# A change to a kernel

A Trainium2 kernel in Tile for eight cores. Each change is traced through the code before it is run; then its result is given, and at the end why.

## The inputs

From the reference program:

~~~python
kernel_name = 'mk_recurrent_d2_jaxref_r8_7bb7ac'
~~~

The reference program's inputs, by name, type and shape, before any split over the cores:

~~~text
L0_attn_x: bfloat16 [2, 1024, 128]
L0_attn_Wqkv: bfloat16 [128, 384]
L0_attn_bqkv: bfloat16 [384]
L0_attn_Wproj: bfloat16 [128, 128]
L0_attn_bproj: bfloat16 [128]
L0_ffn_norm_gamma: bfloat16 [128]
L0_ffn_slot_norm_gamma: bfloat16 [128]
L0_ffn_slot_embeds: bfloat16 [8, 64, 128]
L0_ffn_w1: bfloat16 [8, 128, 512]
L0_ffn_b1: bfloat16 [8, 512]
L0_ffn_w2: bfloat16 [8, 512, 128]
L0_ffn_b2: bfloat16 [8, 128]
L1_attn_w_qkv: bfloat16 [384, 128]
L1_attn_b_qkv: bfloat16 [384]
L1_attn_w_out: bfloat16 [128, 128]
L1_attn_b_out: bfloat16 [128]
L1_ffn_wg: bfloat16 [128, 16]
L1_ffn_bg: bfloat16 [16]
L1_ffn_w1: bfloat16 [16, 128, 32]
L1_ffn_b1: bfloat16 [16, 32]
L1_ffn_w2: bfloat16 [16, 32, 128]
L1_ffn_b2: bfloat16 [16, 128]
L1_ffn_gamma: bfloat16 [128]
L1_ffn_beta: bfloat16 [128]
~~~

## The kernel

This version passes the check below. Parts that the changes do not touch are left out, as marked.

~~~python
import numpy as np
import ml_dtypes
from concourse import mybir
import concourse.bass as bass
F16 = mybir.dt.float16
F32 = mybir.dt.float32
BF = mybir.dt.bfloat16
AF = mybir.ActivationFunctionType
ALU = mybir.AluOpType
AX = mybir.AxisListType
SC = float(8 ** -0.5)
NEG = -1.0e30
RG = [list(range(8))]
MORD = [0, 1, 6, 7, 8, 2, 3, 4, 5]
def input_shard_spec():
    return {}
def _tables():
    T, Dh = 1024, 8
    inv = 1.0 / 10000.0 ** (np.arange(0, Dh, 2, dtype=np.float32) / Dh)
    ang = np.arange(T, dtype=np.float32)[:, None] * inv[None, :]
    cos, sin = np.cos(ang), np.sin(ang)
    f = np.arange(128)
    C = cos[:, (f % 8) // 2].T
    S = sin[:, (f % 8) // 2].T
# ... lines 25 to 32 left out
    for j in range(4):
# ... lines 34 to 38 left out
        for d in range(3):
            t = 0 if d < j else 1
            pen[t, MORD.index(6 + d)] = 0
            w[d, t] = 1
# ... lines 43 to 51 left out
        for t in range(2):
            me = j if t == 0 else 7 - j
            for r in range(4):
                for tt in range(2):
                    q = r if tt == 0 else 7 - r
                    pc[j, :, 88 + t * 8 + r * 2 + tt] = q < me
        pc[j, :, 104] = np.arange(128) % 8 + 1
    pc = pc.reshape(512, 112)
    L = np.zeros((32, 2, 4, 128), np.float32)
    R = np.zeros((32, 2, 4, 32), np.float32)
# ... lines 62 to 67 left out
    BIGM = -1.0e9
    for r in range(32):
        R[r, 0, :, r:] = BIGM
        R[r, 1, :, : (r if r else 32)] = BIGM
    mk = np.concatenate([L.reshape(32, 1024), R.reshape(32, 256)], axis=1)
    mk = np.tile(mk, (4, 1)).astype(ml_dtypes.bfloat16)
    g = np.zeros((128, 128 + 16), np.float32)
    for a in range(128):
        for c in range(128):
            g[a, c] = (a // 8) == (c // 8)
        if a % 8 == 0:
            g[a, 128 + a // 8] = 1
    tri = (np.arange(128)[:, None] < np.arange(128)[None, :]).astype(np.float16)
    return cs, pc, mk, g, tri
def kernel(tc, ins, outs):
    nc = tc.nc
    out = outs[0]
    cs_np, pc_np, mk_np, g_np, tri_np = _tables()
    d_cs = nc.inline_tensor(cs_np, name="tab_cs")
    d_pc = nc.inline_tensor(pc_np, name="tab_pc")
    d_mk = nc.inline_tensor(mk_np, name="tab_mk")
    d_g = nc.inline_tensor(g_np, name="tab_g")
    d_tri = nc.inline_tensor(tri_np, name="tab_tri")
    pid = nc.partition_id()
    b = pid // 4
    j = pid % 4
    def u_of(d):
        return 1 - (j + 3 - d) // 4
    from contextlib import ExitStack
    es = ExitStack()
    ET = mybir.EngineType
    with es:
        cp = es.enter_context(tc.sbuf_pool(name="const", bufs=1))
        wk = es.enter_context(tc.sbuf_pool(name="work", bufs=1))
        pp = es.enter_context(tc.sbuf_pool(name="pp", bufs=10))
        ps = es.enter_context(tc.psum_pool(name="ps", bufs=1))
        es.enter_context(tc.manual_schedule(engines={ET.PE, ET.DVE, ET.Activation}))
        def psB(shape, dt=F32, name="pB"):
            return ps.tile(shape, dt, name=name, tag="B", bufs=6)
        def psM(shape, dt=F32, name="pM"):
            return ps.tile(shape, dt, name=name, tag="M", bufs=1)
        x = ins["L0_attn_x"]
        xf = x[:, :, :].rearrange("b t d -> (b t) d")
        x_own = cp.tile([128, 2, 128], BF, name="x_own")
        nc.sync.dma_start(out=x_own[:, 0, :], in_=xf[bass.ds(b * 1024 + j * 128, 128), :])
        nc.sync.dma_start(out=x_own[:, 1, :], in_=xf[bass.ds(b * 1024 + 896 - j * 128, 128), :])
        W0 = cp.tile([128, 384], BF, name="W0")
        nc.scalar.dma_start(out=W0[:], in_=ins["L0_attn_Wqkv"][:, :])
        b0 = cp.tile([1, 384], BF, name="b0")
        nc.scalar.dma_start(out=b0[:], in_=ins["L0_attn_bqkv"][:].unsqueeze(0))
        se = cp.tile([128, 4, 128], BF, name="se")
        nc.scalar.dma_start(out=se[:], in_=ins["L0_ffn_slot_embeds"][:, :, :].rearrange("(c e) s d -> (e s) c d", e=2))
        pc = cp.tile([128, 112], F32, name="pc")
        nc.sync.dma_start(out=pc[:], in_=d_pc[bass.ds(j * 128, 128), :])
        cs = cp.tile([128, 512], F32, name="cs")
        nc.sync.dma_start(out=cs[:], in_=d_cs[bass.ds(j * 128, 128), :])
        gcol = cp.tile([128, 2], BF, name="gcol")
        nc.sync.dma_start(out=gcol[:, 0:1], in_=ins["L0_ffn_norm_gamma"][:].unsqueeze(1))
        nc.sync.dma_start(out=gcol[:, 1:2], in_=ins["L0_ffn_slot_norm_gamma"][:].unsqueeze(1))
        mk = cp.tile([128, 1280], BF, name="mk")
        nc.sync.dma_start(out=mk[:], in_=d_mk[:, :])
        w1s = cp.tile([128, 2, 512], BF, name="w1s")
        nc.sync.dma_start(out=w1s[:], in_=ins["L0_ffn_w1"][bass.ds(j * 2, 2), :, :].rearrange("e d h -> d e h"))
        b1r = cp.tile([1, 2, 512], BF, name="b1r")
        nc.sync.dma_start(out=b1r[:], in_=ins["L0_ffn_b1"][bass.ds(j * 2, 2), :].unsqueeze(0))
        w2s = cp.tile([128, 2, 4, 128], BF, name="w2s")
        nc.sync.dma_start(out=w2s[:], in_=ins["L0_ffn_w2"][bass.ds(j * 2, 2), :, :].rearrange("e (c p) d -> p e c d", p=128))
        b2r = cp.tile([1, 2, 128], BF, name="b2r")
        nc.sync.dma_start(out=b2r[:], in_=ins["L0_ffn_b2"][bass.ds(j * 2, 2), :].unsqueeze(0))
        Wp0 = cp.tile([128, 128], BF, name="Wp0")
        nc.sync.dma_start(out=Wp0[:], in_=ins["L0_attn_Wproj"][:, :])
        bp0 = cp.tile([1, 128], BF, name="bp0")
        nc.sync.dma_start(out=bp0[:], in_=ins["L0_attn_bproj"][:].unsqueeze(0))
        wq1 = cp.tile([128, 3, 128], BF, name="wq1")
        nc.sync.dma_start(out=wq1[:], in_=ins["L1_attn_w_qkv"][:, :].rearrange("(c p) d -> p c d", p=128))
        wo1 = cp.tile([128, 128], BF, name="wo1")
        nc.sync.dma_start(out=wo1[:], in_=ins["L1_attn_w_out"][:, :])
        b1q = cp.tile([1, 384], BF, name="b1q")
        nc.sync.dma_start(out=b1q[:], in_=ins["L1_attn_b_qkv"][:].unsqueeze(0))
        bo1 = cp.tile([1, 128], BF, name="bo1")
        nc.sync.dma_start(out=bo1[:], in_=ins["L1_attn_b_out"][:].unsqueeze(0))
        wg = cp.tile([128, 16], BF, name="wg")
        nc.sync.dma_start(out=wg[:], in_=ins["L1_ffn_wg"][:, :])
        bg = cp.tile([1, 16], BF, name="bg")
        nc.sync.dma_start(out=bg[:], in_=ins["L1_ffn_bg"][:].unsqueeze(0))
        fw1 = cp.tile([128, 16, 32], BF, name="fw1")
        nc.sync.dma_start(out=fw1[:], in_=ins["L1_ffn_w1"][:, :, :].rearrange("e d f -> d e f"))
        fb1 = cp.tile([128, 4], BF, name="fb1")
        nc.sync.dma_start(out=fb1[:], in_=ins["L1_ffn_b1"][:, :].rearrange("(c e) f -> (e f) c", e=4))
        fw2 = cp.tile([128, 4, 128], BF, name="fw2")
        nc.sync.dma_start(out=fw2[:], in_=ins["L1_ffn_w2"][:, :, :].rearrange("(c e) f d -> (e f) c d", e=4))
        fb2 = cp.tile([16, 128], BF, name="fb2")
        nc.sync.dma_start(out=fb2[:], in_=ins["L1_ffn_b2"][:, :])
        gb = cp.tile([128, 2, 128], BF, name="gb")
        nc.sync.dma_start(out=gb[:, 0, :], in_=ins["L1_ffn_gamma"][:].unsqueeze(0).to_broadcast([128, 128]))
        nc.sync.dma_start(out=gb[:, 1, :], in_=ins["L1_ffn_beta"][:].unsqueeze(0).to_broadcast([128, 128]))
        gsum = cp.tile([128, 144], F32, name="gsum")
        nc.sync.dma_start(out=gsum[:], in_=d_g[:, :])
        tri = cp.tile([128, 128], F16, name="tri")
        nc.sync.dma_start(out=tri[:], in_=d_tri[:, :])
        nhalf = cp.tile([128, 8], F32, name="nhalf")
        nc.vector.memset(nhalf[:], -0.5)
        one4 = cp.tile([128, 8], F32, name="one4")
        nc.vector.memset(one4[:], 1.0)
        I16 = cp.tile([128, 128], F16, name="I16")
        nc.vector.memset(I16[:], 0.0)
        nc.gpsimd.affine_select(out=I16[:], in_=I16[:], pattern=[[-1, 128]], compare_op=ALU.not_equal, fill=1.0, base=0, channel_multiplier=1)
        I32 = cp.tile([128, 128], F32, name="I32")
        nc.vector.memset(I32[:], 0.0)
        nc.gpsimd.affine_select(out=I32[:], in_=I32[:], pattern=[[-1, 128]], compare_op=ALU.not_equal, fill=1.0, base=0, channel_multiplier=1)
        warm = cp.tile([128, 8], F32, name="warm")
        nc.gpsimd.tensor_tensor(out=warm[:, 0:2], in0=one4[:, 0:2], in1=nhalf[:, 0:2], op=ALU.pow)
        nc.scalar.activation(warm[:, 4:6], one4[:, 0:2], AF.Exp)
        ones_bf = cp.tile([1, 256], BF, name="ones_bf")
        nc.vector.memset(ones_bf[:], 1.0)
        ones32 = cp.tile([128, 128], F32, name="ones32")
        nc.vector.memset(ones32[:], 1.0)
        ones16 = cp.tile([128, 128], F16, name="ones16")
        nc.vector.memset(ones16[:], 1.0)
        zrow = cp.tile([1, 288], F16, name="zrow")
        nc.vector.memset(zrow[:], 0.0)
        mpad = cp.tile([128, 4, 2, 128], F16, name="mpad")
        nc.vector.memset(mpad[:], 0.0)
        def swap_w(dst, src, eng):
            sv = src.rearrange("p (g two) -> p g two", two=2)
            dv = dst.rearrange("p (g two) -> p g two", two=2)
            eng.tensor_scalar(out=dv[:, :, 0], in0=sv[:, :, 1], scalar1=-1.0, scalar2=None, op0=ALU.mult)
            eng.tensor_copy(dv[:, :, 1], sv[:, :, 0])
        class QKV:
            pass
        def qkv_bias(br, brs, name):
            q = QKV()
            q.name, q.br, q.brs = name, br, brs
            q.pK = psB([128, 2, 256], name="pK" + name)
            q.pQ = psB([128, 2, 256], name="pQ" + name)
            q.pV = psB([128, 2, 128], name="pV" + name)
            for (pt, o) in ((q.pK, 128), (q.pQ, 0)):
                nc.tensor.matmul(pt[:, 0, :], lhsT=br[:, o:o + 128], rhs=ones_bf[:], start=True, stop=False)
                nc.tensor.matmul(pt[:, 1, :], lhsT=brs[:, o:o + 128], rhs=ones_bf[:], start=False, stop=False)
            for t in range(2):
                nc.tensor.matmul(q.pV[:, t, :], lhsT=ones_bf[:, 0:128], rhs=br[:, 256:384], start=(t == 0), stop=False)
            q.send = wk.tile([128, 2, 272], F16, name="send" + name)
            q.va = q.send[:, :, 128:272].rearrange("p t (h n) -> p t h n", n=9)
            nc.gpsimd.memset(q.va[:, :, :, 8:9], 1.0)
            return q
        def qkv_mm(q, xT, W, Ws):
            for t in range(2):
                nc.tensor.matmul(q.pV[:, t, :], lhsT=xT[:, t * 128:t * 128 + 128], rhs=W[:, 256:384], start=False, stop=(t == 1))
            for (pt, o) in ((q.pK, 128), (q.pQ, 0)):
                nc.tensor.matmul(pt[:, 0, :], lhsT=W[:, o:o + 128], rhs=xT[:], start=False, stop=False)
                nc.tensor.matmul(pt[:, 1, :], lhsT=Ws[:, o:o + 128], rhs=xT[:], start=False, stop=True)
        def v_evac(q):
            nc.scalar.activation(q.va[:, :, :, 0:8], q.pV[:].rearrange("p t (h n) -> p t h n", n=8), AF.Copy)
        def rope(pt, dst, name):
            t1 = wk.tile([128, 256], F32, name="ra" + name)
            t2 = wk.tile([128, 256], F32, name="rb" + name)
            nc.vector.tensor_tensor(out=t1[:], in0=pt[:, 0, :], in1=cs[:, 0:256], op=ALU.mult)
            nc.vector.tensor_tensor(out=t2[:], in0=pt[:, 1, :], in1=cs[:, 256:512], op=ALU.mult)
            nc.vector.tensor_tensor(out=dst, in0=t1[:].rearrange("p (t k) -> p t k", t=2),
                                    in1=t2[:].rearrange("p (t k) -> p t k", t=2), op=ALU.add)
        def q_side(q):
            q.Qr = wk.tile([128, 2, 128], F16, name="Qr" + q.name)
            rope(q.pQ, q.Qr[:], "q" + q.name)
            q.Qx = wk.tile([128, 2, 4, 128], F16, name="Qx" + q.name)
            for g in range(4):
                nc.vector.tensor_scalar(out=q.Qx[:, :, g, :], in0=q.Qr[:], scalar1=pc[:, 82 + g:83 + g], scalar2=None, op0=ALU.mult)
            q.Qd = wk.tile([128, 3, 4, 128], F16, name="Qd" + q.name)
            for d in range(3):
                nc.gpsimd.tensor_copy(q.Qd[:, d:d + 1, :, :], q.Qx[:, bass.ds(u_of(d), 1), :, :])
        def sc(s):
            return pc[:, 78 + 2 * s:79 + 2 * s], pc[:, 79 + 2 * s:80 + 2 * s]
        def k_own(q):
            q.Ks = [wk.tile([128, 9, 128], F16, name=f"Ks{s}{q.name}") for s in range(2)]
            for s in range(2):
                a, c = sc(s)
                nc.scalar.activation(q.Ks[s][:, 0:2, :], q.send[:, :, 0:128], AF.Identity, scale=a, bias=c)
        class KV:
            def __init__(self, q, recv):
                self.q, self.rv = q, recv[:].rearrange("p (r t) c -> p r t c", t=2)
                self.srcs = [recv[:, bass.ds(b * 8 + 2 * d + u_of(d) * 3, 1), :] for d in range(3)]
                q.Vs = wk.tile([128, 4, 144], F16, name="Vs" + q.name)
                q.Vd = wk.tile([128, 3, 2, 144], F16, name="Vd" + q.name)
            def kx(self, s):
                a, c = sc(s)
                nc.scalar.activation(self.q.Ks[s][:, 2:6, :], self.rv[:, bass.ds(b * 4, 4), 0, 0:128], AF.Identity, scale=a, bias=c)
            def kd(self, s):
                a, c = sc(s)
                for d in range(3):
                    nc.scalar.activation(self.q.Ks[s][:, 6 + d:7 + d, :], self.srcs[d][:, :, 0:128], AF.Identity, scale=a, bias=c)
            def vd(self):
                for d in range(3):
                    for t in range(2):
                        nc.gpsimd.tensor_scalar(out=self.q.Vd[:, d, t:t + 1, :], in0=self.srcs[d][:, :, 128:272], scalar1=pc[:, 72 + 2 * d + t:73 + 2 * d + t], scalar2=None, op0=ALU.mult)
            def vs(self):
                nc.scalar.activation(self.q.Vs[:], self.rv[:, bass.ds(b * 4, 4), 0, 128:272], AF.Copy)
        def rows(i):
            return slice(32 * i, 32 * i + 32)
        def mask_mms(bank, i, which, n):
            res = []
            for kb in range(4):
                res.append((bank[:, 0:128 * n].rearrange("p (s k) -> p s k", s=n)[:, :, 32 * kb:32 * kb + 32],
                            mk[rows(i), which * 512 + kb * 128: which * 512 + kb * 128 + 128],
                            mk[rows(i), 1024 + which * 128: 1024 + which * 128 + 32 * n].rearrange("p (s k) -> p s k", s=n)))
            return res
        def emit(groups):
            n = max(len(g) for g in groups) if groups else 0
            for k in range(n):
                for g in groups:
                    if k < len(g):
                        o, l, r = g[k]
                        nc.tensor.matmul(o, lhsT=l, rhs=r, start=(k == 0), stop=(k == len(g) - 1))
        class Attn:
            def __init__(self, q):
                self.q, self.name = q, q.name
                n = q.name
                self.O = ps.tile([128, 2, 16, 9], F32, name="O" + n, tag="O", bufs=1)
                nc.tensor.matmul(self.O[:].rearrange("p t h n -> p (t h n)"), lhsT=zrow[:, 0:128], rhs=zrow[:], start=True, stop=False)
                self.Qa = wk.tile([128, 2, 4, 128], F16, name="Qa" + n)
                self.Qad = wk.tile([128, 3, 4, 128], F16, name="Qad" + n)
                self.Ms = [wk.tile([128, 2, 4, 9], F32, name=f"M{s}{n}") for s in range(2)]
            def s_unit(self, kind, g, i):
                q = self.q
                s, hh = g // 2, g % 2
                Ks = q.Ks[s]
                bank = psB([128, 512], name="sb")
                if kind == "W":
                    mm = [(bank[:, 128 * (2 * h2 + t):128 * (2 * h2 + t) + 128], q.Qx[rows(i), t, 2 * s + h2, :], Ks[rows(i), t, :])
                          for h2 in range(2) for t in range(2)] + mask_mms(bank, i, 0, 4)
                    o, n = self.Ms[s][:, :, i, 0:2], 4
                elif kind == "X":
                    mm = [(bank[:], q.Qx[rows(i), 1, g, :], Ks[rows(i), 2:6, :])]
                    o, n = self.Ms[s][:, hh, i, 5:9], 4
                else:
                    mm = [(bank[:, 128 * d:128 * d + 128], q.Qd[rows(i), d, g, :], Ks[rows(i), 6 + d, :]) for d in range(3)]
                    o, n = self.Ms[s][:, hh, i, 2:5], 3
                def red():
                    iv = bank[:, 0:128 * n].rearrange("p (c k) -> p c k", c=n)
                    if kind == "W":
                        iv = bank[:].rearrange("p (a c k) -> p a c k", a=2, c=2)
                    nc.vector.tensor_reduce(out=o, in_=iv, op=ALU.max, axis=AX.X)
                return mm, red
            def combine_dve(self, g, i0, ni):
                s, hh = g // 2, g % 2
                mt = wk.tile([128, 2, 9 * ni], F32, name="mt" + self.name, tag=f"mt{ni}", bufs=2)
                nc.vector.tensor_tensor(out=mt[:], in0=self.Ms[s][:, hh, i0:i0 + ni].rearrange("p i c -> p (i c)").unsqueeze(1).to_broadcast([128, 2, 9 * ni]),
                                        in1=pc[:, 0:72].rearrange("p (t c) -> p t c", t=2)[:, :, 0:9 * ni], op=ALU.add)
                off = (16 if s == 0 else 0) + hh
                mo = mpad[:, g, :, :].rearrange("p t (i c) -> p t i c", c=32)[:, :, i0:i0 + ni, off]
                nc.vector.tensor_reduce(out=mo, in_=mt[:].rearrange("p t (i c) -> p t i c", c=9), op=ALU.max, axis=AX.X, negate=True)
            def combine_pe(self, g, i0, ni):
                pm = psB([128, 2, 128], name="pm")
                r = slice(32 * i0, 32 * (i0 + ni))
                nc.tensor.matmul(pm[:], lhsT=I16[:], rhs=self.q.Qx[:, :, g, :], start=True, stop=False)
                for t in range(2):
                    nc.tensor.matmul(pm[:, t, :], lhsT=mpad[:, g, t, :], rhs=I16[:], start=False, stop=(t == 1))
                nc.scalar.activation(self.Qa[r, :, g, :], pm[r], AF.Copy)
                for d in range(3):
                    nc.gpsimd.tensor_copy(self.Qad[r, d:d + 1, g, :], self.Qa[r, bass.ds(u_of(d), 1), g, :])
            def t_unit(self, kind, g, i):
                q = self.q
                s = g // 2
                Ks, Qa, Qad = q.Ks[s], self.Qa, self.Qad
                bank = psB([128, 512], name="tb")
                w = 512
                if kind == "X":
                    mm = [(bank[:, 128 * c:128 * c + 128], Ks[rows(i), 2 + c, :], Qa[rows(i), 1, g, :]) for c in range(4)]
                    pvs = [(128 * c, 2 + c, 4 * i + g) for c in range(4)]
                elif kind == "Y":
                    mm = [(bank[:, 128 * c:128 * c + 128], Ks[rows(i), c, :], Qa[rows(i), c, g, :]) for c in range(2)]
                    mm += [(bank[:, 256 + 128 * d:384 + 128 * d], Ks[rows(i), 6 + d, :], Qad[rows(i), d, g, :]) for d in range(2)]
                    mm += mask_mms(bank, i, 1, 2)
                    pvs = [(128 * c, sl, 4 * i + g) for c, sl in enumerate((0, 1, 6, 7))]
                else:
                    w = 256
                    mm = [(bank[:, 0:256], Ks[rows(i), 8, :], Qad[rows(i), 2, 2 * s:2 * s + 2, :])]
                    pvs = [(128 * h2, 8, 4 * i + 2 * s + h2) for h2 in range(2)]
                P = pp.tile([128, 512], F16, name="P")
                def ex():
                    nc.scalar.activation(P[:, 0:w], bank[:, 0:w], AF.Exp, scale=SC)
                def pv():
                    O = self.O
                    for col, slot, h in pvs:
                        if slot >= 6:
                            nc.tensor.matmul(O[:, :, h, :], lhsT=P[:, col:col + 128], rhs=q.Vd[:, slot - 6, :, 9 * h:9 * h + 9], start=False, stop=False)
                        else:
                            v = q.send[:, slot, 128 + 9 * h:137 + 9 * h] if slot < 2 else q.Vs[:, slot - 2, 9 * h:9 * h + 9]
                            nc.tensor.matmul(O[:, 0 if slot == 0 else 1, h, :], lhsT=P[:, col:col + 128], rhs=v, start=False, stop=False)
                return mm, ex, pv
            def pre(self, s, i0):
                us = [self.s_unit("W", 2 * s, i) for i in (i0, i0 + 1)]
                emit([u[0] for u in us])
                for u in us:
                    u[1]()
            def run(self, fill):
                S, T = [], []
                for g in range(4):
                    halves = [(0, 2), (2, 2)] if g in (0, 3) else [(0, 4)]
                    for i0 in (0, 2):
                        S.append(([("X", g, i0), ("X", g, i0 + 1)], None))
# ... lines 367 to 374 left out
                        T.append([("Y", g, i0), ("Y", g, i0 + 1)])
                    if g % 2 == 1:
                        T.append([("Z", g, 0), ("Z", g, 1)])
                        T.append([("Z", g, 2), ("Z", g, 3)])
                ready = {}
                pend_pe, pend_pv = [None, None], [[], []]
                si = step = 0
                def avail(u):
                    return all(ready.get((g, i), 10 ** 9) <= step for _, g, i in u)
                def pick(busy, limit):
                    res, n = [], 0
                    for u in list(T):
                        w = len(u) if u[0][0] != "Z" else 1
                        if n + w <= limit and avail(u) and u[0][2] not in busy:
                            T.remove(u)
                            res.append(u)
                            n += w
                    return res
                while si < len(S) or T or any(pend_pv):
                    groups, reds, exs, pvs = [], [], [], []
                    cb = None
                    busy = set()
                    if si < len(S):
                        us, cb = S[si]
                        si += 1
                        busy.add(us[0][2])
                        for u in us:
                            mm, red = self.s_unit(*u)
                            groups.append(mm)
                            reds.append(red)
                        ts = pick(busy, 2) or pick(set(), 2)
                    else:
                        ts = pick(set(), 2)
                        if ts:
                            ts += pick({ts[0][0][2]}, 2) or pick(set(), 2)
                    for us in ts:
                        for u in us:
                            mm, ex, pv = self.t_unit(*u)
                            groups.append(mm)
                            exs.append(ex)
                            pvs.append(pv)
                    emit(groups)
                    for f in reds:
                        f()
                    for f in exs:
                        f()
                    pend_pv.append(pvs)
                    for f in pend_pv.pop(0):
                        f()
                    pend_pe.append(cb)
                    c = pend_pe.pop(0)
                    if c:
                        self.combine_pe(*c)
                        for i in range(c[1], c[1] + c[2]):
                            ready[(c[0], i)] = step + 1
                    if cb:
                        self.combine_dve(*cb)
                    for f in fill.pop(step, []):
                        f()
                    step += 1
                for k in sorted(fill):
                    for f in fill[k]:
                        f()
                nc.tensor.matmul(self.O[:].rearrange("p t h n -> p (t h n)"), lhsT=zrow[:, 0:128], rhs=zrow[:], start=False, stop=True)
                return self.O
        def attn_out(O, Wp, bp, name):
            rl = wk.tile([128, 2, 16], F32, name="rl" + name)
            nc.vector.reciprocal(out=rl[:], in_=O[:, :, :, 8])
            on = wk.tile([128, 2, 16, 8], F16, name="on" + name)
            nc.vector.tensor_tensor(out=on[:].rearrange("p t h n -> p (t h) n"), in0=O[:, :, :, 0:8].rearrange("p t h n -> p (t h) n"),
                                    in1=rl[:].rearrange("p t h -> p (t h)").unsqueeze(2).to_broadcast([128, 32, 8]), op=ALU.mult)
            pt = psB([128, 2, 128], F16, name="pot")
            pso = psB([128, 2, 128], name="pso")
            for t in range(2):
                nc.tensor.matmul(pso[:, t, :], lhsT=ones_bf[:, 0:128], rhs=bp[:], start=(t == 0), stop=False)
            for t in range(2):
                nc.tensor.transpose(pt[:, t, :], on[:, t].rearrange("p h n -> p (h n)"), I16[:])
            oT = wk.tile([128, 2, 128], F16, name="oT" + name)
            nc.scalar.activation(oT[:], pt[:], AF.Copy)
            for t in range(2):
                nc.tensor.matmul(pso[:, t, :], lhsT=oT[:, t, :], rhs=Wp, start=False, stop=(t == 1))
            return pso
        def bn(src, name):
            st = wk.tile([128, 2, 6], F32, name="st" + name)
            mv = wk.tile([128, 2, 2], F32, name="mv" + name)
            for t in range(2):
                nc.vector.bn_stats(out=st[:, t, :], in_=src[:, t, :])
                nc.vector.bn_aggr(out=mv[:, t, :], in_=st[:, t, :])
            return mv
        def layer_norm_stats(src, name):
            mv = bn(src, name)
            ve = wk.tile([128, 2], F32, name="ve" + name)
            nc.vector.tensor_scalar(out=ve[:], in0=mv[:, :, 1], scalar1=1e-5, scalar2=None, op0=ALU.add)
            rs = wk.tile([128, 2], F32, name="rs" + name)
            nc.gpsimd.tensor_tensor(out=rs[:], in0=ve[:], in1=nhalf[:, 0:2], op=ALU.pow)
            return mv, rs
        def normalize(dst, src, mv, rs):
            for t in range(2):
                nc.vector.tensor_scalar(out=dst[:, t, :], in0=src[:, t, :], scalar1=mv[:, t, 0:1], scalar2=rs[:, t:t + 1],
                                        op0=ALU.subtract, op1=ALU.mult)
        recv0 = wk.tile([128, 16, 272], F16, name="recv0")
        zTr = wk.tile([128, 8, 256], F16, name="zTr")
        zr = wk.tile([128, 8, 2, 128], F16, name="zr")
        ss = wk.tile([128, 4], F32, name="ss")
        sq = wk.tile([128, 128], F32, name="sq")
# ... lines 480 to 482 left out
        ve4 = wk.tile([128, 2, 2], F32, name="ve4")
        nc.vector.tensor_scalar(out=ve4[:, 0, :], in0=mv0[:, :, 1], scalar1=1e-5, scalar2=None, op0=ALU.add)
        nc.vector.scalar_tensor_tensor(out=ve4[:, 1, :], in0=ve4[:, 0, :], scalar=1e-24 / 128, in1=mv0[:, :, 1], op0=ALU.mult, op1=ALU.max)
        rs4 = wk.tile([128, 2, 2], F32, name="rs4")
        for a in range(2):
            nc.gpsimd.tensor_tensor(out=rs4[:, a, :], in0=ve4[:, a, :], in1=nhalf[:, 0:2], op=ALU.pow)
        W0s = cp.tile([128, 256], BF, name="W0s")
        swap_w(W0s[:], W0[:, 0:256], nc.vector)
        b0s = cp.tile([1, 256], BF, name="b0s")
# ... lines 492 to 494 left out
        xh = wk.tile([128, 2, 128], F16, name="xh")
        normalize(xh, x_own, mv0, rs4[:, 0, :])
        nbz = wk.tile([128, 2], F32, name="nbz")
        nc.vector.scalar_tensor_tensor(out=nbz[:], in0=mv0[:, :, 0], scalar=-1.0, in1=rs4[:, 1, :], op0=ALU.mult, op1=ALU.mult)
        z = wk.tile([128, 2, 128], F16, name="z")
# ... lines 500 to 504 left out
        xT = wk.tile([128, 256], F16, name="xT")
        nc.vector.tensor_copy(xT[:], pxt[:].rearrange("p t k -> p (t k)"))
        nc.vector.tensor_scalar(out=ss[:], in0=ss[:], scalar1=1e-24, scalar2=None, op0=ALU.max)
        sr = wk.tile([128, 4], F32, name="sr")
        nc.gpsimd.tensor_tensor(out=sr[:], in0=ss[:], in1=nhalf[:, 0:4], op=ALU.pow)
        pzt = psB([128, 2, 128], F16, name="pzt")
        for t in range(2):
            nc.tensor.transpose(pzt[:, t, :], z[:, t, :], I16[:])
        zT = wk.tile([128, 256], F16, name="zT")
# ... lines 514 to 525 left out
        seh = wk.tile([128, 4, 128], F16, name="seh")
# ... lines 527 to 531 left out
        gg = wk.tile([128, 2], F32, name="gg")
        nc.vector.tensor_copy(gg[:], gcol[:])
        gp = wk.tile([128, 1], F32, name="gp")
        nc.vector.scalar_tensor_tensor(out=gp[:], in0=gg[:, 0:1], scalar=float(128 ** 0.5), in1=gg[:, 1:2], op0=ALU.mult, op1=ALU.mult)
        k_own(q0)
        snT = wk.tile([128, 512], F16, name="snT")
        nc.scalar.activation(snT[:], psn[:].rearrange("p c k -> p (c k)"), AF.Copy, scale=gp[:])
        snTo = wk.tile([128, 128], F16, name="snTo")
        nc.gpsimd.tensor_copy(snTo[:], snT[:, bass.ds(j * 128, 128)])
        q_side(q0)
        Dm = wk.tile([128, 8, 128], F16, name="Dm")
        slo = wk.tile([128, 128], F16, name="slo")
        slT = wk.tile([128, 128], F16, name="slT")
        hT = wk.tile([128, 8, 64], F16, name="hT")
        eo = wk.tile([128, 128], F16, name="eo")
        eor = wk.tile([128, 8, 128], F16, name="eor")
        Cb = wk.tile([128, 2, 512], F16, name="Cb")
        csum = wk.tile([128, 2], F32, name="csum")
        CT = wk.tile([128, 2, 4, 128], F16, name="CT")
        hrs = wk.tile([128, 2], F32, name="hrs")
        g0 = wk.tile([128, 2, 128], F32, name="g0")
        th0 = wk.tile([128, 2, 128], F32, name="th0")
        u0 = wk.tile([128, 2, 128], F32, name="u0")
        def f_dt():
            pd = psM([128, 8, 128], F16, name="pd")
            for c in range(8):
                nc.tensor.transpose(pd[:, c, :], DT[:, 128 * c:128 * c + 128], I16[:])
            nc.scalar.activation(Dm[:], pd[:], AF.Copy)
            nc.vector.tensor_reduce(out=rds[:], in_=dsum[:], op=ALU.add, axis=AX.X)
            nc.vector.reciprocal(out=rds[:], in_=rds[:])
        def f_sl():
            psl = psM([128, 128], name="psl")
            for n in range(8):
                nc.tensor.matmul(psl[:], lhsT=Dm[:, n, :], rhs=zr[:, bass.ds(b * 4 + n // 2, 1), n % 2, :], start=(n == 0), stop=(n == 7))
            nc.scalar.activation(slo[:], psl[:], AF.Copy, scale=rds[:])
        def f_slt():
            pst = psM([128, 128], F16, name="pst")
            nc.tensor.transpose(pst[:], slo[:], I16[:])
            nc.scalar.activation(slT[:], pst[:], AF.Copy, scale=gg[:, 0:1])
        def f_h():
            ph = psM([128, 8, 64], name="ph")
            for e in range(2):
                for c in range(4):
                    k = 4 * e + c
                    nc.tensor.matmul(ph[:, k, :], lhsT=b1r[:, e, 128 * c:128 * c + 128], rhs=ones_bf[:, 0:64], start=(k == 0), stop=False)
            for e in range(2):
                for c in range(4):
                    k = 4 * e + c
                    nc.tensor.matmul(ph[:, k, :], lhsT=w1s[:, e, 128 * c:128 * c + 128], rhs=slT[:, 64 * e:64 * e + 64], start=False, stop=(k == 7))
            nc.scalar.activation(hT[:], ph[:], AF.Gelu)
        def f_eo():
            peo = psM([128, 128], name="peo")
            for e in range(2):
                pe_ = peo[64 * e:64 * e + 64, :]
                nc.tensor.matmul(pe_, lhsT=ones_bf[:, 0:64], rhs=b2r[:, e, :], start=True, stop=False)
                for c in range(4):
                    nc.tensor.matmul(pe_, lhsT=hT[:, 4 * e + c, :], rhs=w2s[:, e, c, :], start=False, stop=(c == 3))
            nc.scalar.activation(eo[:], peo[:], AF.Copy)
            with tc.collective(replica_groups=RG, shared_outs=[eor[:]], sems=1) as cc:
                (s_,) = cc.sems
                cc.remote_dma_broadcast_einops(eor[:], eo[:], remote_sem=s_, repeat="R p c -> S p R c")
                cc.wait_inc(s_, 16, acquire=[eor[:]])
        def f_cb(t):
            def f():
                pc_ = psM([128, 512], name="pcb")
                nc.tensor.matmul(pc_[:], lhsT=zT[:, 128 * t:128 * t + 128], rhs=snT[:], start=True, stop=True)
                nm = wk.tile([128, 1], F32, name=f"nm{t}")
                nc.vector.tensor_reduce(out=nm[:], in_=pc_[:], op=ALU.max, axis=AX.X, negate=True)
                nc.scalar.activation(Cb[:, t, :], pc_[:], AF.Exp, bias=nm[:], accum_out=csum[:, t:t + 1])
            return f
        def f_ct(t):
            def f():
                pct = psM([128, 4, 128], F16, name="pct")
                for c in range(4):
                    nc.tensor.transpose(pct[:, c, :], Cb[:, t, 128 * c:128 * c + 128], I16[:])
                nc.scalar.activation(CT[:, t], pct[:], AF.Copy)
            return f
        def f_g0():
            nc.vector.reciprocal(out=hrs[:], in_=csum[:])
            nc.vector.tensor_scalar(out=hrs[:], in0=hrs[:], scalar1=0.5, scalar2=None, op0=ALU.mult)
            pf = psM([128, 2, 128], name="pf")
            for t in range(2):
                for c in range(4):
                    nc.tensor.matmul(pf[:, t, :], lhsT=CT[:, t, c, :], rhs=eor[:, bass.ds(b * 4 + c, 1), :], start=(c == 0), stop=(c == 3))
            for t in range(2):
                nc.scalar.activation(th0[:, t, :], pf[:, t, :], AF.Tanh, scale=hrs[:, t:t + 1])
                nc.vector.tensor_scalar(out=u0[:, t, :], in0=pf[:, t, :], scalar1=hrs[:, t:t + 1], scalar2=None, op0=ALU.mult)
            nc.vector.scalar_tensor_tensor(out=g0[:], in0=th0[:], scalar=1.0, in1=u0[:], op0=ALU.add, op1=ALU.mult)
        W1 = cp.tile([128, 512], BF, name="W1")
        W1s = cp.tile([128, 256], BF, name="W1s")
        b1qs = cp.tile([1, 256], BF, name="b1qs")
        wg32 = cp.tile([128, 16], F32, name="wg32")
        bg32 = cp.tile([1, 16], F32, name="bg32")
        fb132 = cp.tile([128, 4], F32, name="fb132")
        gbh = cp.tile([128, 2, 128], F32, name="gbh")
        def f_w1():
            Ibf = cp.tile([128, 128], BF, name="Ibf")
            nc.gpsimd.tensor_copy(Ibf[:], I16[:])
            pw = psM([128, 4, 128], BF, name="pw")
            for c in range(3):
                nc.tensor.transpose(pw[:, c, :], wq1[:, c, :], Ibf[:])
            nc.tensor.transpose(pw[:, 3, :], wo1[:], Ibf[:])
            nc.scalar.activation(W1[:], pw[:].rearrange("p c k -> p (c k)"), AF.Copy)
            swap_w(W1s[:], W1[:, 0:256], nc.gpsimd)
            swap_w(b1qs[:], b1q[:, 0:256], nc.gpsimd)
            nc.gpsimd.tensor_copy(wg32[:], wg[:])
            nc.gpsimd.tensor_copy(bg32[:], bg[:])
            nc.gpsimd.tensor_copy(fb132[:], fb1[:])
            nc.gpsimd.tensor_scalar(out=gbh[:], in0=gb[:], scalar1=0.5, scalar2=None, op0=ALU.mult)
        pl = [psB([128, 512], name="pl") for _ in range(2)]
        mx2 = wk.tile([128, 2], F32, name="mx2")
        for h in range(2):
            nc.tensor.matmul(pl[h][:].rearrange("p (r c) -> p r c", r=2), lhsT=snTo[:], rhs=zTr[:, bass.ds(b * 4 + 2 * h, 2), :], start=True, stop=True)
            nc.vector.tensor_reduce(out=mx2[:, h:h + 1], in_=pl[h][:], op=ALU.max, axis=AX.X)
        nmx = wk.tile([128, 1], F32, name="nmx")
        nc.vector.tensor_reduce(out=nmx[:], in_=mx2[:], op=ALU.max, axis=AX.X, negate=True)
        DT = wk.tile([128, 1024], F16, name="DT")
        dsum = wk.tile([128, 2], F32, name="dsum")
        for h in range(2):
            nc.scalar.activation(DT[:, 512 * h:512 * h + 512], pl[h][:], AF.Exp, bias=nmx[:], accum_out=dsum[:, h:h + 1])
        rds = wk.tile([128, 1], F32, name="rds")
        kv0 = KV(q0, recv0)
        kv0.vd()
        at0.pre(0, 0)
        at0.pre(0, 2)
        f_dt()
        at0.pre(1, 0)
        kv0.kx(0)
        f_sl()
        at0.pre(1, 2)
        kv0.kd(0)
        f_slt()
        def f_v():
            nc.scalar.activation(warm[:, 6:8], one4[:, 0:2], AF.Exp)
            kv0.vs()
            kv0.kx(1)
        O0 = at0.run({0: [f_h, f_v], 2: [f_eo], 3: [lambda: kv0.kd(1)], 5: [f_cb(0)], 7: [f_ct(0)],
                      9: [f_cb(1)], 11: [f_ct(1)], 13: [f_w1], 17: [f_g0]})
        s0 = attn_out(O0, Wp0[:], bp0, "0")
        x1 = cp.tile([128, 2, 128], F32, name="x1")
        sg = wk.tile([128, 2, 128], F32, name="sg")
        nc.vector.tensor_tensor(out=sg[:], in0=s0[:], in1=g0[:], op=ALU.mult)
        nc.vector.tensor_tensor(out=x1[:], in0=sg[:], in1=x_own[:], op=ALU.add)
        q1 = qkv_bias(b1q, b1qs, "1")
        at1 = Attn(q1)
        recv1 = wk.tile([128, 16, 272], F16, name="recv1")
        rrecv = wk.tile([128, 8, 32], F32, name="rrecv")
        mv1, rs1 = layer_norm_stats(x1, "1")
        xh1 = wk.tile([128, 2, 128], F32, name="xh1")
# ... lines 681 to 684 left out
        xT1 = wk.tile([128, 256], F16, name="xT1")
        nc.vector.tensor_copy(xT1[:], px1[:].rearrange("p t k -> p (t k)"))
        xT32 = wk.tile([128, 256], F32, name="xT32")
        nc.scalar.activation(xT32[:], px1[:].rearrange("p t k -> p (t k)"), AF.Copy)
        qkv_mm(q1, xT1, W1, W1s)
        v_evac(q1)
        rope(q1.pK, q1.send[:, :, 0:128], "k1")
        prt = psM([128, 2, 16], name="prt")
        for t in range(2):
            nc.tensor.matmul(prt[:, t, :], lhsT=xT32[:, 128 * t:128 * t + 128], rhs=wg32[:], start=(t == 0), stop=False)
            nc.tensor.matmul(prt[:, t, :], lhsT=ones32[0:1, :], rhs=bg32[:], start=False, stop=(t == 1))
        lg = wk.tile([128, 2, 16], F32, name="lg")
        nc.vector.tensor_copy(lg[:], prt[:])
        t8 = wk.tile([128, 2, 8], F32, name="t8")
        nl = wk.tile([128, 2], F32, name="nl")
        for t in range(2):
            nc.vector.max(out=t8[:, t, :], in_=lg[:, t, :])
        nc.vector.tensor_scalar(out=nl[:], in0=t8[:, :, 0], scalar1=-1.0, scalar2=None, op0=ALU.mult)
        ee = wk.tile([128, 2, 16], F32, name="ee")
        esum = wk.tile([128, 2], F32, name="esum")
        mk2 = wk.tile([128, 2, 16], F32, name="mk2")
        for t in range(2):
            nc.scalar.activation(ee[:, t, :], lg[:, t, :], AF.Exp, bias=nl[:, t:t + 1], accum_out=esum[:, t:t + 1])
            nc.vector.tensor_scalar(out=mk2[:, t, :], in0=lg[:, t, :], scalar1=t8[:, t, 1:2], scalar2=None, op0=ALU.is_ge)
        k_own(q1)
        nc.vector.reciprocal(out=esum[:], in_=esum[:])
        mm = wk.tile([128, 2, 16], F32, name="mm")
        for t in range(2):
            nc.vector.scalar_tensor_tensor(out=mm[:, t, :], in0=ee[:, t, :], scalar=esum[:, t:t + 1], in1=mk2[:, t, :], op0=ALU.mult, op1=ALU.mult)
        with tc.collective(replica_groups=RG, shared_outs=[recv1[:], rrecv[:]], sems=2) as cc:
            s1_, s2_ = cc.sems
            cc.remote_dma_broadcast_einops(recv1[:], q1.send[:], remote_sem=s1_, repeat="R p t c -> S p (R t) c")
            cc.remote_dma_broadcast_einops(rrecv[:], mm[:].rearrange("p t e -> p (t e)"), remote_sem=s2_, repeat="R p c -> S p R c")
            cc.wait_inc(s1_, 16, acquire=[recv1[:]])
            cc.wait_inc(s2_, 16, acquire=[rrecv[:]])
        q_side(q1)
        hT1 = wk.tile([128, 4, 256], F16, name="hT1")
        for c in range(4):
            pf1 = psB([128, 256], name="pf1")
            nc.tensor.matmul(pf1[:], lhsT=fw1[:, 4 * c:4 * c + 4, :].rearrange("p e f -> p (e f)"), rhs=xT1[:], start=True, stop=True)
            nc.scalar.activation(hT1[:, c, :], pf1[:], AF.Gelu, bias=fb132[:, c:c + 1])
        nc.scalar.activation(warm[:, 6:8], one4[:, 0:2], AF.Exp)
        for s_ in range(2):
            for i0_ in (0, 2):
                at1.pre(s_, i0_)
        kv1 = KV(q1, recv1)
        kv1.vd()
        kv1.kx(0)
        kv1.kd(0)
        kv1.vs()
        kv1.kx(1)
        kv1.kd(1)
        R = {}
        v = wk.tile([128, 8, 16], F32, name="v")
        vo = wk.tile([128, 2, 16], F32, name="vo")
        vR = wk.tile([128, 2, 512], F32, name="vR")
        vrep = wk.tile([128, 8, 16, 8], F32, name="vrep")
        junk = wk.tile([128, 512], BF, name="junk")
        junkA = wk.tile([128, 512], BF, name="junkA")
        STEP = [2.0]
        for _ in range(9):
            STEP.append(float(np.float32(STEP[-1] / 9.0)))
        NP = 8
        def r_v():
            mo = rrecv[:, bass.ds(b * 4, 4), :]
            mx = rrecv[:, bass.ds(4 - b * 4, 4), :]
            den = wk.tile([128, 4, 32], F32, name="den")
            vf = v[:].rearrange("p (r t) e -> p r (t e)", t=2)
            nc.gpsimd.tensor_copy(den[:], mx)
            nc.vector.scalar_tensor_tensor(out=den[:], in0=mo, scalar=1e-6, in1=den[:], op0=ALU.add, op1=ALU.add)
            nc.vector.reciprocal(out=den[:], in_=den[:])
            nc.vector.scalar_tensor_tensor(out=vf, in0=mo, scalar=2.0, in1=den[:], op0=ALU.mult, op1=ALU.mult)
            nc.gpsimd.tensor_copy(vrep[:], v[:].unsqueeze(3).to_broadcast([128, 8, 16, 8]))
            nc.gpsimd.tensor_copy(vo[:].rearrange("p t e -> p (t e)").unsqueeze(1), vf[:, bass.ds(j, 1), :])
            R["lo"] = wk.tile([128, 1], F32, name="lo")
            nc.vector.memset(R["lo"][:], 0.0)
        def r_t(h):
            def f():
                pvr = psM([128, 4, 128], F32, name="pvr")
                for c in range(4):
                    nc.tensor.transpose(pvr[:, c, :], vrep[:, 4 * h + c].rearrange("p e k -> p (e k)"), I32[:])
                nc.scalar.activation(vR[:, h, :], pvr[:].rearrange("p c k -> p (c k)"), AF.Copy)
            return f
        def r_count(it):
            st = STEP[it + 1]
            thr = wk.tile([128, 1], F32, name=f"thr{it}")
            nc.vector.scalar_tensor_tensor(out=thr[:], in0=pc[:, 104:105], scalar=st, in1=R["lo"][:], op0=ALU.mult, op1=ALU.add)
            ca = wk.tile([128, 1], F32, name=f"ca{it}")
            nc.scalar.activation(junkA[:], vR[:, 1, :], AF.Sign, scale=-1.0, bias=thr[:], accum_out=ca[:])
            cd_ = wk.tile([128, 1], F32, name=f"cb{it}")
            nc.vector.tensor_scalar(out=junk[:], in0=vR[:, 0, :], scalar1=thr[:], scalar2=0.0, op0=ALU.is_ge, op1=ALU.add, accum_out=cd_[:])
            cnt = wk.tile([128, 1], F32, name=f"cnt{it}")
            nc.vector.scalar_tensor_tensor(out=cnt[:], in0=ca[:], scalar=-0.5, in1=cd_[:], op0=ALU.mult, op1=ALU.add)
            R["cd"] = wk.tile([128, 1], F32, name=f"cd{it}")
            nc.vector.tensor_scalar(out=R["cd"][:], in0=cnt[:], scalar1=256.0, scalar2=st, op0=ALU.is_ge, op1=ALU.mult)
        def r_pass(it):
            def f():
                if it > 0:
                    pn = psM([128, 1], name="pn")
                    nc.tensor.matmul(pn[:], lhsT=gsum[:, 0:128], rhs=R["cd"][:], start=True, stop=True)
                    lo2 = wk.tile([128, 1], F32, name=f"lo{it}")
                    nc.vector.tensor_tensor(out=lo2[:], in0=pn[:], in1=R["lo"][:], op=ALU.add)
                    R["lo"] = lo2
                if it < NP:
                    r_count(it)
            return f
        th = wk.tile([128, 2, 16], F32, name="th")
        cc12 = wk.tile([128, 2, 8, 16], F16, name="cc12")
        ge = wk.tile([128, 8, 16], F16, name="ge")
        oc = wk.tile([128, 2, 2, 16], F16, name="oc")
        c2m = wk.tile([128, 2, 8, 16], F16, name="c2m")
        sel = wk.tile([128, 2, 16], F16, name="sel")
        def r_thr():
            lo, step = R["lo"], STEP[NP]
            lh = wk.tile([128, 2], F32, name="lh")
            nc.vector.tensor_copy(lh[:, 0:1], lo[:])
            gt = wk.tile([128, 1], F32, name="gt")
            nc.vector.tensor_scalar(out=gt[:], in0=lo[:], scalar1=0.0, scalar2=step, op0=ALU.is_gt, op1=ALU.mult)
            nc.vector.tensor_scalar(out=lh[:, 1:2], in0=lo[:], scalar1=gt[:], scalar2=1e-30, op0=ALU.add, op1=ALU.max)
            dd = wk.tile([128, 2, 16], F32, name="dd")
            for h in range(2):
                nc.vector.tensor_scalar(out=dd[:, h, :], in0=gsum[:, 128:144], scalar1=lh[:, h:h + 1], scalar2=None, op0=ALU.mult)
            R["dd"] = dd
        def r_cls():
            pth = psM([128, 2, 16], name="pth")
            nc.tensor.matmul(pth[:].rearrange("p q e -> p (q e)"), lhsT=ones32[:], rhs=R["dd"][:].rearrange("p q e -> p (q e)"), start=True, stop=True)
            nc.vector.tensor_copy(th[:], pth[:])
            nc.vector.tensor_tensor(out=cc12[:, 0], in0=v[:], in1=th[:, 1:2, :].to_broadcast([128, 8, 16]), op=ALU.is_gt)
            nc.vector.tensor_tensor(out=ge[:], in0=v[:], in1=th[:, 0:1, :].to_broadcast([128, 8, 16]), op=ALU.is_ge)
            nc.vector.tensor_tensor(out=cc12[:, 1], in0=ge[:], in1=cc12[:, 0], op=ALU.subtract)
            nc.vector.tensor_tensor(out=oc[:, 0], in0=vo[:], in1=th[:, 1:2, :].to_broadcast([128, 2, 16]), op=ALU.is_gt)
            nc.vector.tensor_tensor(out=oc[:, 1], in0=vo[:], in1=th[:, 0:1, :].to_broadcast([128, 2, 16]), op=ALU.is_ge)
            nc.vector.tensor_tensor(out=oc[:, 1], in0=oc[:, 1], in1=oc[:, 0], op=ALU.subtract)
            for t in range(2):
                nc.vector.tensor_tensor(out=c2m[:, t], in0=cc12[:, 1], in1=pc[:, 88 + 8 * t:96 + 8 * t].unsqueeze(2).to_broadcast([128, 8, 16]), op=ALU.mult)
        def r_sel():
            pu = psM([128, 2, 16], name="pu")
            for t in range(2):
                nc.tensor.matmul(pu[:, t, :], lhsT=tri[:], rhs=oc[:, 1, t, :], start=(t == 0), stop=False)
                for n in range(8):
                    nc.tensor.matmul(pu[:, t, :], lhsT=ones16[:], rhs=cc12[:, 0, n, :], start=False, stop=False)
                    nc.tensor.matmul(pu[:, t, :], lhsT=ones16[:], rhs=c2m[:, t, n, :], start=False, stop=(n == 7 and t == 1))
            nc.vector.scalar_tensor_tensor(out=sel[:], in0=pu[:], scalar=512.0, in1=oc[:, 1], op0=ALU.is_lt, op1=ALU.mult)
            nc.vector.tensor_tensor(out=sel[:], in0=sel[:], in1=oc[:, 0], op=ALU.add)
            nc.vector.tensor_copy(srep[:].rearrange("p t e f -> p (t e) f"), sel[:].rearrange("p t e -> p (t e)").unsqueeze(2).to_broadcast([128, 32, 32]))
        z1 = wk.tile([128, 2, 128], F32, name="z1")
        hs = wk.tile([128, 2, 4, 128], F16, name="hs")
        selT = wk.tile([16, 2, 128], F16, name="selT")
        srep = wk.tile([128, 2, 16, 32], F16, name="srep")
        uz = wk.tile([128, 2, 128], F32, name="uz")
        tz = wk.tile([128, 2, 128], F32, name="tz")
        g1 = wk.tile([128, 2, 128], F32, name="g1")
        def r_hs(t):
            def f():
                if t == 0:
                    pst2 = psM([16, 2, 128], F16, name="pst2")
                    for tt in range(2):
                        nc.tensor.transpose(pst2[:, tt, :], sel[:, tt, :], I16[:])
                    nc.scalar.activation(selT[:], pst2[:], AF.Copy)
                pse = psM([128, 4, 128], F16, name="pse")
                for c in range(4):
                    nc.tensor.transpose(pse[:, c, :], srep[:, t, 4 * c:4 * c + 4, :].rearrange("p e f -> p (e f)"), I16[:])
                nc.vector.tensor_tensor(out=hs[:, t], in0=pse[:], in1=hT1[:, :, 128 * t:128 * t + 128], op=ALU.mult)
            return f
        def r_fo():
            pfo = psM([128, 2, 128], name="pfo")
            for t in range(2):
                nc.tensor.matmul(pfo[:, t, :], lhsT=selT[:, t, :], rhs=fb2[:], start=(t == 0), stop=False)
                for c in range(4):
                    nc.tensor.matmul(pfo[:, t, :], lhsT=hs[:, t, c, :], rhs=fw2[:, c, :], start=False, stop=(c == 3 and t == 1))
            nc.vector.tensor_tensor(out=z1[:], in0=pfo[:], in1=xh1[:], op=ALU.add)
            R["mvz"], R["rsz"] = layer_norm_stats(z1, "z")
        def r_g1():
            normalize(uz, z1, R["mvz"], R["rsz"])
            nc.gpsimd.tensor_tensor(out=uz[:], in0=uz[:], in1=gbh[:, 0:1, :].to_broadcast([128, 2, 128]), op=ALU.mult)
            nc.gpsimd.tensor_tensor(out=uz[:], in0=uz[:], in1=gbh[:, 1:2, :].to_broadcast([128, 2, 128]), op=ALU.add)
        def r_g1b():
            nc.scalar.activation(tz[:], uz[:], AF.Tanh)
            nc.vector.scalar_tensor_tensor(out=g1[:], in0=tz[:], scalar=1.0, in1=uz[:], op0=ALU.add, op1=ALU.mult)
# ... lines 864 to 876 left out
        sg1 = wk.tile([128, 2, 128], F32, name="sg1")
        nc.vector.tensor_tensor(out=sg1[:], in0=s1[:], in1=g1[:], op=ALU.mult)
        yo = wk.tile([128, 2, 128], BF, name="yo")
        nc.vector.tensor_tensor(out=yo[:], in0=sg1[:], in1=x1[:], op=ALU.add)
        yr = wk.tile([128, 8, 2, 128], BF, name="yr")
# ... lines 882 to 885 left out
        for bb in range(2):
            ov = out[bb].rearrange("(n p) d -> p n d", p=128)
            nc.sync.dma_start(out=ov[:, 0:4, :], in_=yr[:, 4 * bb:4 * bb + 4, 0, :])
            for r in range(4):
                eng = nc.scalar if r % 2 == 0 else nc.sync
                eng.dma_start(out=ov[:, 7 - r, :], in_=yr[:, 4 * bb + r, 1, :])
~~~

## The check

Each version is built for the chip and then run in the instruction-level simulator with its race detector on. The run must end, and the outputs must be finite and agree with the reference within bounds. A version can fail by a data race, a semaphore race, a deadlock, NaN or inf, wrong values, a read of memory that it has not written, or a refusal by the build. The simulator fills memory that was never written with NaN and refuses most reads of bytes that still belong to an earlier tile. Tile gives a tile its slot at its first write; tiles of one tag take their slots in the order in which the code first writes them, while other ready work may be reordered; a deadlock over slots is found when the kernel is built.

## Change 1, to the kernel above

~~~diff
--- before.py
+++ after.py
@@ -103,7 +103,9 @@
         ps = es.enter_context(tc.psum_pool(name="ps", bufs=1))
         es.enter_context(tc.manual_schedule(engines={ET.PE, ET.DVE, ET.Activation}))
         def psB(shape, dt=F32, name="pB"):
-            return ps.tile(shape, dt, name=name, tag="B", bufs=6)
+            return ps.tile(shape, dt, name=name, tag="S", bufs=3)
+        def psT(shape, dt=F32, name="pT"):
+            return ps.tile(shape, dt, name=name, tag="T", bufs=3)
         def psM(shape, dt=F32, name="pM"):
             return ps.tile(shape, dt, name=name, tag="M", bufs=1)
         x = ins["L0_attn_x"]
@@ -199,7 +201,7 @@
             q = QKV()
             q.name, q.br, q.brs = name, br, brs
             q.pK = psB([128, 2, 256], name="pK" + name)
-            q.pQ = psB([128, 2, 256], name="pQ" + name)
+            q.pQ = psT([128, 2, 256], name="pQ" + name)
             q.pV = psB([128, 2, 128], name="pV" + name)
             for (pt, o) in ((q.pK, 128), (q.pQ, 0)):
                 nc.tensor.matmul(pt[:, 0, :], lhsT=br[:, o:o + 128], rhs=ones_bf[:], start=True, stop=False)
@@ -315,7 +317,7 @@
                 mo = mpad[:, g, :, :].rearrange("p t (i c) -> p t i c", c=32)[:, :, i0:i0 + ni, off]
                 nc.vector.tensor_reduce(out=mo, in_=mt[:].rearrange("p t (i c) -> p t i c", c=9), op=ALU.max, axis=AX.X, negate=True)
             def combine_pe(self, g, i0, ni):
-                pm = psB([128, 2, 128], name="pm")
+                pm = psT([128, 2, 128], name="pm")
                 r = slice(32 * i0, 32 * (i0 + ni))
                 nc.tensor.matmul(pm[:], lhsT=I16[:], rhs=self.q.Qx[:, :, g, :], start=True, stop=False)
                 for t in range(2):
@@ -323,11 +325,11 @@
                 nc.scalar.activation(self.Qa[r, :, g, :], pm[r], AF.Copy)
                 for d in range(3):
                     nc.gpsimd.tensor_copy(self.Qad[r, d:d + 1, g, :], self.Qa[r, bass.ds(u_of(d), 1), g, :])
-            def t_unit(self, kind, g, i):
+            def t_unit(self, kind, g, i, alloc):
                 q = self.q
                 s = g // 2
                 Ks, Qa, Qad = q.Ks[s], self.Qa, self.Qad
-                bank = psB([128, 512], name="tb")
+                bank = alloc([128, 512], name="tb")
                 w = 512
                 if kind == "X":
                     mm = [(bank[:, 128 * c:128 * c + 128], Ks[rows(i), 2 + c, :], Qa[rows(i), 1, g, :]) for c in range(4)]
@@ -407,9 +409,9 @@
                         ts = pick(set(), 2)
                         if ts:
                             ts += pick({ts[0][0][2]}, 2) or pick(set(), 2)
-                    for us in ts:
+                    for k, us in enumerate(ts):
                         for u in us:
-                            mm, ex, pv = self.t_unit(*u)
+                            mm, ex, pv = self.t_unit(*u, psB if k == 1 and not reds else psT)
                             groups.append(mm)
                             exs.append(ex)
                             pvs.append(pv)
@@ -638,7 +640,7 @@
             nc.gpsimd.tensor_copy(bg32[:], bg[:])
             nc.gpsimd.tensor_copy(fb132[:], fb1[:])
             nc.gpsimd.tensor_scalar(out=gbh[:], in0=gb[:], scalar1=0.5, scalar2=None, op0=ALU.mult)
-        pl = [psB([128, 512], name="pl") for _ in range(2)]
+        pl = [psT([128, 512], name="pl") for _ in range(2)]
         mx2 = wk.tile([128, 2], F32, name="mx2")
         for h in range(2):
             nc.tensor.matmul(pl[h][:].rearrange("p (r c) -> p r c", r=2), lhsT=snTo[:], rhs=zTr[:, bass.ds(b * 4 + 2 * h, 2), :], start=True, stop=True)
@@ -720,7 +722,7 @@
         q_side(q1)
         hT1 = wk.tile([128, 4, 256], F16, name="hT1")
         for c in range(4):
-            pf1 = psB([128, 256], name="pf1")
+            pf1 = psT([128, 256], name="pf1")
             nc.tensor.matmul(pf1[:], lhsT=fw1[:, 4 * c:4 * c + 4, :].rearrange("p e f -> p (e f)"), rhs=xT1[:], start=True, stop=True)
             nc.scalar.activation(hT1[:, c, :], pf1[:], AF.Gelu, bias=fb132[:, c:c + 1])
         nc.scalar.activation(warm[:, 6:8], one4[:, 0:2], AF.Exp)
~~~

### Trace

1. The hunks in order.
- `psB` moves from `tag="B", bufs=6` to `tag="S", bufs=3`, and a new `psT` has `tag="T", bufs=3`.
- `q.pQ` moves to T; `pK` and `pV` stay in S.
- `pm` in `combine_pe` moves to T.
- `t_unit` takes `alloc`, which allocates its bank.
- `run` enumerates `ts` and passes `psB if k == 1 and not reds else psT`.
- The two `pl` tiles move to T.
- The four `pf1` tiles move to T.

No semaphore, shape, operand or index changes.

2. Space. Before: B 6, M 1, O 1 gives 8 banks. After: S 3, T 3, M 1, O 1 gives 8. The Trainium skill's PSUM page gives 8 banks of 2 KiB per partition. The largest tile, [128,512] F32, is 2048 bytes, one bank. It fits exactly.

3. Names. `psT` is defined beside `psB` in the kernel scope, so the later methods see it. `alloc([128, 512], name="tb")` matches both signatures. The only printed caller of `t_unit` passes the new argument. The loop variable `k` is rebound later by `for k in sorted(fill)`, with no use in between that needs the old value.

4. Criterion for slots. PE, DVE and Activation are under `manual_schedule`, so each keeps the written order. A cycle arises where a tile's first matmul needs a slot whose reader depends on a PE instruction written later. Each place is tested that way.

5. Layer 0 start. Lines 492 to 494 and 500 to 504 are left out, so the exact place of `qkv_bias` is not seen. If pK0 and pV0 hold two S slots, `pxt`, whose allocation is left out, takes at most the third. Does `pzt` then block? `nc.vector.tensor_copy(xT[:], pxt[:]...)` is written before the `pzt` transposes, and `pxt` needs only its own transposes, so the slot returns. `psn` comes later, and its evacuation into `snT` is printed before any `pre`. The zT evacuation and the K rope are in left-out lines; nothing printed puts a fourth live tile there.

6. T at the same place. pQ0 holds one slot until `q_side(q0)`, which is written before `pl`. The two `pl` tiles are then first written with at most one other T tile live. Their readers are the reduces and the two `AF.Exp` activations before `at0.pre`. Closed.

7. `pre`. Two W units take two S banks, emitted interleaved, then both `red` calls. The next `pre` takes the third slot and one freed by the first `red`, whose matmuls are complete in PE order. `f_dt`, `f_sl` and `f_slt` use M. No cycle.

8. `run`, S phase. A step allocates two S banks for the score units. With `reds` non-empty every T-list unit uses `psT`. An X or Y entry has weight 2, so one entry, two banks. `pm` is written after `emit`, as the third T tile. At the next step the two new tiles need the previous `ex` reads, already written on Activation and dependent only on completed earlier matmuls. The next step's S banks likewise wait on the previous `red`. All holds for a first trip, for a middle trip with `pm`, and for the last S trip.

9. Z is the suspicious entry: `w = len(u) if u[0][0] != "Z" else 1`, yet it holds two units and so two banks. Can `pick` return two Z entries in one step, making four T banks with three slots? In the S phase `busy` holds one of 0 and 2, so both would need the same i, from g = 1 and g = 3. If it happened, each Z bank has a single matmul, done in round k=0 of `emit`. The fourth waits only for the first Z's `ex`, which waits only for the first Z matmul. That makes a wait, not a cycle.

10. Tail, `reds` empty. Two X or Y entries: T 2, S 2. `[Z, Z]`: T 2, S 2. `[Z, Z, Y]`: k=0 gives T 2, k=1 gives S 2, k=2 gives T 2, four in T. Round 0 order is Za, Zb (T), Zc, Zd (S), Y1, Y2 (T). Y2 waits for `ex` of Za, first on Activation in this step and fed by the single matmul already issued. It proceeds.

11. The dangerous order is `[Y, Z, Z]`. T would hold Y1, Y2, Zc, and Zd would be fourth. `ex(Y1)` precedes `ex(Zc)` on Activation and needs Y1's later rounds, which follow Zd's first matmul on PE. That would be a cycle. Can the list arise? The first pick is `pick(set(), 2)` in list order, so an available Z of g=1 is taken before any g=2 or g=3 entry. A second pick with two Z entries under `{ts[0][0][2]}` must be Z(1,i) and Z(3,i), while the first pick is an X or Y ahead of Z(1,i), hence of g=0 or g=1.

12. Run by hand, with lines 367 to 374 left out and four S steps per g assumed. `pend_pe` starts as two Nones, so a combine written at step k becomes ready at k+3. g=1 is ready at 10, and its four entries go at 10 to 13. One Z(1) goes at 14. The other goes at 15, or at 16 as the first pick. g=3 is ready only from 16 to 18. No g=0 or g=1 entry is left by then, so step 11's list does not form. With a last lone X or Y of g=3, the second pick masks its i and finds one Z(3), two banks in S; being non-empty, it never reaches the fallback that would take both. The last trip has `[Z(3,0), Z(3,2)]` or one Z, two banks per tag at most.

13. Layer 1. `attn_out` takes `pt` and `pso` in S; `pt` is evacuated by `oT`, and `pso` is read by `sg` before `qkv_bias(b1q...)`. Then pK1 and pV1 hold S 2, pQ1 holds T 1. `px1`, whose allocation is left out, takes at most the third S slot, read by xT1 and xT32 before `qkv_mm`. `q_side(q1)` frees pQ1 before `pf1`, and each `pf1` is read by its Gelu at once. Closed.

14. Races and accumulation. Each moved tile owns a whole bank, and its first matmul has `start=True`, so clearing the bank's bits harms no other live tile. PE-to-reader order stays with Tile's tracking of the same tiles.

15. Weighing: the riskiest new access is the fourth T tile in a tail step. It is closed by Z's single `mm = [(bank[:, 0:256], ...)]` and by list order in `pick`, which keeps Z(1) ahead of g=2. The residue is the hidden S and T construction and the hidden startup allocations. The forecast is a pass, with a slot deadlock as the main alternative.

Verdict before the run: it passes the check (chance of passing: 82 in 100).

### Result

The version passed the check.

## Why change 1 passed

A near version deadlocked:

~~~text
concourse.bass_interp.DeadlockException: Deadlock detected!
Tile tb_1015 (needed by I-1020, InstMatmult from kernel.py::280) is waiting for a slot of tag 'T' of pool 'ps' (bufs=3); all of that tag's slots are held by tb_1009, tb_1011, tb_1013.
If the tiles on a line above must be live at the same time, raise bufs= for their tag or give some of them another tag.
Core 0, ins I-1021, InstMatmult from kernel.py::280 deadlocked waiting for instruction I-1020, InstMatmult from kernel.py::280 to start in instruction I-1021
Core 0, ins I-1022, InstMatmult from kernel.py::280 deadlocked waiting for instruction I-1021, InstMatmult from kernel.py::280 to start in instruction I-1022
[cut]
~~~

From that version to this one:

~~~diff
--- before.py
+++ after.py
@@ -326,9 +326,9 @@
                 for d in range(3):
                     nc.gpsimd.tensor_copy(self.Qad[r, d:d + 1, g, :], self.Qa[r, bass.ds(u_of(d), 1), g, :])
-            def t_unit(self, kind, g, i):
+            def t_unit(self, kind, g, i, alloc):
                 q = self.q
                 s = g // 2
                 Ks, Qa, Qad = q.Ks[s], self.Qa, self.Qad
-                bank = psT([128, 512], name="tb")
+                bank = alloc([128, 512], name="tb")
                 w = 512
                 if kind == "X":
@@ -410,7 +410,7 @@
                         if ts:
                             ts += pick({ts[0][0][2]}, 2) or pick(set(), 2)
-                    for us in ts:
+                    for k, us in enumerate(ts):
                         for u in us:
-                            mm, ex, pv = self.t_unit(*u)
+                            mm, ex, pv = self.t_unit(*u, psB if k == 1 and not reds else psT)
                             groups.append(mm)
                             exs.append(ex)
~~~

The easiest place to break is a step of `run` with `reds` empty: two picked X or Y entries make four banks, and T has `bufs=3`. `emit` goes round by round (`for k in range(n): for g in groups`), so round 0 writes all four banks before any group's round 1. An X group has 4 matmuls and a Y group 8. The `ex` that lets go of the first bank needs that group's last round, which PE issues after the fourth bank's first matmul. With all four in T, this is a cycle.

The near version did that with `bank = psT(...)`. Its message has tb_1015 waiting for tag 'T' while tb_1009, tb_1011 and tb_1013 hold its three slots. Likely these are the four banks of one such step; the message names no entries.

`psB if k == 1 and not reds else psT` puts the second entry in S: two banks in T, two in S. With `reds` empty there are no score banks in S, so it has room. While scoring, S holds two score banks and T takes the two banks of one X, Y or Z entry, with `pm` as third at most.

The rule comes from the message (slots of a tag) and the code (the order in `emit`).

On a chip. No chip run of this version is shown, and a pass in the simulator leaves that open.

The trace in hindsight. Right for the real cause. Step 10 decided it ("Two X or Y entries: T 2, S 2"), with step 11 tracing how a fourth T bank would close the cycle. No step's conclusion is found false, but step 12's "No g=0 or g=1 entry is left by then" is too wide: by its own words a Z of g=1 may still go at 16, so it holds only for X and Y entries, which is all that step 11's list needs. The recount agrees: two Nones in `pend_pe` give readiness at k+3, and the tail holds two banks per tag for two entries. Step 12's schedule rests on left-out lines, four S steps per g being assumed. Steps 5 and 13 rest on hidden allocations. The pass settles that the build meets no slot cycle there, so `[Y, Z, Z]` does no harm in the schedule that was built; it does not confirm step 12's step numbers.

To carry over. When one tag's slots are split over two and matmuls of several groups are interleaved, count the banks that round 0 opens together per tag, in the tail as well as the steady steps; a multi-round group's reader cannot free its bank before later rounds.
